# A change to a kernel

A Trainium2 kernel in raw Bass. Each change is traced through the code before it is run; then its result is given, and at the end why.

## The inputs

The reference program's inputs, by name, type and shape:

~~~text
L0_attn_hidden_states: float32 [1, 2048, 128]
L0_attn_Wq: float32 [128, 128]
L0_attn_Wk: float32 [128, 128]
L0_attn_Wv: float32 [128, 128]
L0_attn_Wg: float32 [128, 128]
L0_attn_Wo: float32 [128, 128]
L0_attn_lepe_w: float32 [128, 1, 5]
L0_attn_lepe_b: float32 [128]
L0_ffn_Wqkv: float32 [6, 128, 3072]
L0_ffn_q_scale: float32 [6, 64]
L0_ffn_k_scale: float32 [6, 64]
L0_ffn_Wo: float32 [6, 1024, 128]
L0_ffn_ln_g: float32 [6, 128]
L0_ffn_ln_b: float32 [6, 128]
L0_ffn_W1: float32 [6, 128, 682]
L0_ffn_b1: float32 [6, 682]
L0_ffn_W2: float32 [6, 341, 128]
L0_ffn_b2: float32 [6, 128]
~~~

## The kernel

This version passes the check below. Parts that the changes do not touch are left out, as marked.

~~~python
from contextlib import ExitStack
import concourse.bass as bass
import numpy as np
from concourse import mybir
F32 = mybir.dt.float32
F32R = mybir.dt.float32r
BF16 = mybir.dt.bfloat16
ALU = mybir.AluOpType
ACT = mybir.ActivationFunctionType
AX = mybir.AxisListType
P = 128
S = 2048
D = 128
T = 256
G = S // T
C = T // P
NCH = S // P
T1 = 512
G1 = S // T1
C1 = T1 // P
W = 32
NW = P // W
DEPTH = 6
N = DEPTH * G
H = 16
DH = 64
HALF = DH // 2
HQ = 4
HP = H // 2
INNER = H * DH
F = 341
FT = [(0, 128), (128, 128), (256, 85)]
KEYS = 2 * W
H1, DK = 8, 16
KLEPE = 5
NEG = -1e25
TINY = 1e-24
LN_EPS = 1e-5
QK_SCALE = 8.0
LG, LB, B1A, B1G, B2 = 0, 1, 2, 5, 8
VB, KB, QB = 0, 1, 2
HIGH = ("whv_done", "whk_done", "whq_done")
LOW = ("wlv_done", "wlk_done", "wlq_done")
PTB, WO, NORM, FF = 4, 5, 6, 7
SCHEDULE = """b_rcq a_mx0 a_xs+1 a_vs0 a_v0 a_v1 b_rq a_my0 a_x0 a_xh+1 b_scale0 a_rot0 a_vs1 a_y0 b_lnq b_max0 a_sqy0 b_rqt
    b_sub0 b_s0 a_rot1 b_nrm0 a_sqx0 a_mx1 b_s1 a_my1 a_x1 a_y1 c_xb a_sqy1 a_rl c_wo w_h0 b_s2 b_sum0 b_sub1
    a_norm0 a_xl+1 w_h1 a_sqx1 b_exp0 c_xs c_zl a_rck c_mu w_l0 b_s3 c_var b_nrm1 c_zsq a_halo a_x2 a_lnk a_rot2
    c_rs a_rot3 a_y2 a_rh a_sqy2 b_pt0 b_pto0 b_scale1 b_pt1 c_zh b_att0 w_l2 b_max1 b_att1 a_sp0 b_pto1 a_sqx2
    c_h0 c_zn b_exp1 a_mx2 a_sp1 a_my2 b_oto0 c_gelu0 b_sum1 b_wo a_x3 c_wl c_gelu1 a_kn0 b_pto2 c_h1 b_pt2 c_hm0
    a_y3 a_kn1 b_xb a_mx3 a_sqy3 a_sqx3 b_pt3 c_hm1 c_wh b_att2 c_h2 a_norm1 w_h2 a_my3 c_hm2 b_att3 b_pto3 c_down
    c_gelu2 c_fin w_l1 b_oto1""".split()
LAG = {"w": 0, "a": 0, "b": 1, "c": 2}
EARLY = """a_xs0 a_xh0 a_xl0 a_halo0 a_v0 a_vs0 a_v1 a_vs1 a_x0 a_y0 a_mx0 a_my0 a_sqy0 a_sqx0 a_rot0
    a_x1 a_y1 a_mx1 a_my1 a_sqy1 a_sqx1 a_rot1 a_norm0 a_sum0 a_rck0 a_lnk0 a_rh0 a_rl0 a_sp0 a_sp1 a_kn0 a_kn1
    a_x2 a_y2 a_mx2 a_my2 a_sqy2 a_sqx2 a_rot2""".split()
def part(token):
    name, plus = (token[:-2], 1) if token.endswith("+1") else (token, 0)
    return name.rstrip("0123456789"), int(name[-1]) if name[-1].isdigit() else 0, LAG[token[0]] - plus
def run(parts, tail):
    for it in range(-1, N + 2):
        for name, i, lag in map(part, SCHEDULE):
            early = it == lag and name + str(i) in EARLY
            if name in parts and 0 <= it - lag < N and not early:
                parts[name](it - lag, i)
        if it >= N:
            for g in range(G - 2) if it == N else (G - 2, G - 1):
                tail(g)
def constants():
    f32 = np.float32
    t = np.arange(S, dtype=f32)
    half = np.arange(0, DH, 2, dtype=f32)
    inv_freq = (f32(1.0) / f32(10000.0) ** (half / f32(DH))).astype(f32)
    freqs = (t[:, None] * inv_freq[None, :]).astype(f32)
    base = ((half + f32(0.4 * DH)) / f32(1.4 * DH)).astype(f32)
    scale = (base[None, :] ** ((t - S // 2) / (W // 2)).astype(f32)[:, None]).astype(f32)
    cos, sin = np.cos(freqs), np.sin(freqs)
    per_token = [cos * scale, sin * scale, cos / scale, sin / scale]
    rope = np.stack([np.concatenate([a.T] * HQ, 0) for a in per_token], 1).astype(f32)
    rope = np.ascontiguousarray(rope.reshape(P, 4, G, T).transpose(2, 0, 1, 3))
    both = lambda a: np.concatenate([a, a], 1)
    inv1 = (f32(1.0) / f32(10000.0) ** (np.arange(0, DK, 2, dtype=f32) / f32(DK))).astype(f32)
    fr1 = (t[:, None] * inv1[None, :]).astype(f32)
    c1, s1 = both(np.cos(fr1)), both(np.sin(fr1))
    s1[:, :DK // 2] *= -1
    rope1 = np.stack([c1, s1], 1).astype(f32).reshape(NCH, P, 2, DK).transpose(1, 0, 2, 3)
    a = np.arange(P) % W
    kk = np.arange(KEYS)
    seen = (kk[None, :] >= a[:, None]) & (kk[None, :] <= a[:, None] + W)
    first = seen & ~((np.arange(P)[:, None] < W) & (kk[None, :] < W))
    mask = np.where(np.stack([first, seen, np.roll(first, W, 0)], 1), 0.0, NEG)
    ind = np.zeros((P, W), f32)
    sel = np.zeros((P, HQ, P), f32)
    for hq in range(HQ):
        ind[hq * W:(hq + 1) * W, hq] = 1
        for q in range(HQ):
            sel[W * q + hq, q, hq * W:(hq + 1) * W] = 1
    blk = (np.arange(P)[:, None] // DK == np.arange(P)[None, :] // DK).astype(f32)
    return {
        "c_rope": rope,
        "c_rope1": np.ascontiguousarray(rope1),
        "c_mask": mask.astype(f32),
        "c_ident": np.eye(P, dtype=f32),
        "c_ind": ind,
        "c_sel": sel,
        "c_blk": blk,
    }
def program(nc, a):
    with ExitStack() as ctx:
        def sb(name, shape, dt=F32):
            return ctx.enter_context(nc.sbuf_tensor(name, shape, dt))
        def sem(name):
            return ctx.enter_context(nc.semaphore(name))
        ps = ctx.enter_context(nc.psum_tensor("ps", [P, 8, 512], F32))
        XA = sb("XA", [P, 1 + S])
        XB = sb("XB", [P, 1 + 2 * T])
        rope = sb("rope", [P, 2, 4, T])
        wh = sb("wh", [P, 3 * INNER], F32R)
        wl = sb("wl", [P, 3 * INNER], F32R)
        wo = sb("wo", [P, HP, D])
        w1h = sb("w1h", [P, 2 * F], F32R)
        w1l = sb("w1l", [P, 2 * F], F32R)
        w2 = sb("w2", [P, 3, D])
        veca = sb("veca", [P, 2, 4])
        vecc = sb("vecc", [P, 2, 9])
        KK = sb("KK", [P, HP * W + 2 * HP * T])
        Kh = KK[:, 0:HP * W].rearrange("p (h k) -> p h k", h=HP)
        Kb = KK[:, HP * W:HP * (W + T)].rearrange("p (h t) -> p h t", h=HP)
        Kt = KK[:, HP * (W + T):HP * (W + 2 * T)].rearrange("p (x q t) -> p x q t", x=2, q=HQ)
        def last_and_first(rows, h):
            step = HP * W + h * (T - W)
            return KK[rows, h * W:h * W + 2 * step].rearrange("p (a k) -> p a k", a=2)[:, :, 0:W]
        Qtb = sb("Qtb", [P, 2, 2, HQ, T])
        UV = sb("UV", [P, 2, 4, 2 * T])
        sq = sb("sq", [P, 2, 2, 2 * T])
        xs = sb("xs", [P, T])
        xh = sb("xh", [P, 2, T], F32R)
        xl = sb("xl", [P, 2, T], F32R)
        raw = sb("raw", [P, 3 * INNER])
        w1raw = sb("w1raw", [P, 2 * F])
        Vs = sb("Vs", [P, 2, C, 512])
        V2 = sb("V2", [P, 2, 4 * C, 512])
        E = sb("E", [P, C, HP, 2, KEYS])
        PT = sb("PT", [P, HP, P])
        OT = sb("OT", [P, C, HP, P])
        R = sb("R", [P, 2, T])
        Rh = sb("Rh", [P, T], F32R)
        Rl = sb("Rl", [P, T], F32R)
        rq = sb("rq", [P, C, HQ, HQ])
        mx = sb("mx", [P, C, H])
        rs = sb("rs", [P, C, H])
        ri = sb("ri", [P, C, H])
        zs = sb("zs", [P, T])
        zr = sb("zr", [P, T])
        zh = sb("zh", [P, T], F32R)
        zl = sb("zl", [P, T], F32R)
        hid = sb("hid", [P, 3, T])
        mask = sb("mask", [P, 3, KEYS], BF16)
        identb = sb("identb", [P, P], BF16)
        fourb = sb("fourb", [P, P], BF16)
        ident = sb("ident", [P, P])
        ind = sb("ind", [P, W])
        sel = sb("sel", [P, HQ, P], F32R)
        mean = sb("mean", [P, P])
        cen = sb("cen", [P, P])
        ln256 = sb("ln256", [P, 1])
        eps = sb("eps", [P, 1])
        zq = hid[:, 0, :]
        hf = D // 2
        V2flat = V2[:, :, :, :].rearrange("p a w n -> p (a w n)")
        xt = V2flat[:, 3 * S:4 * S].rearrange("p (c n) -> p c n", c=NCH)
        xn = V2flat[:, 0:S].rearrange("p (c n) -> p c n", c=NCH)
        w0 = 2 * S + 512
        wc = V2flat[:, w0:w0 + KLEPE * D].rearrange("p (i n) -> p i n", i=KLEPE)
        lrow = V2flat[:, w0 + KLEPE * D:w0 + 2 * KLEPE * D].rearrange("p (i n) -> p i n", i=KLEPE)
        xr = raw[:, 0:S].rearrange("p (c n) -> p c n", c=NCH)
        Qt = Qtb[:, 0, :, :, :]
        Qb = Qtb[:, 1, :, :, :].rearrange("p h j t -> p (h j) t")
        Qflat = Qtb[:, :, :, :, :].rearrange("p a h j t -> p (a h j t)")
        qT = Qflat[:, 0:S]
        wb = Qflat[:, S:S + 5 * P]
        kvs = Qflat[:, S + 5 * P:S + 6 * P]
        ksb = Qflat[:, S + 6 * P:S + 7 * P]
        blk = Qflat[:, S + 7 * P:S + 8 * P]
        lw = Qflat[:, S + 8 * P:S + 8 * P + KLEPE + 1]
        ksum = Qflat[:, S + 8 * P + 8:S + 8 * P + 9]
        vsum = Qflat[:, S + 8 * P + 9:S + 8 * P + 10]
        xsum = Qflat[:, S + 8 * P + 10:S + 8 * P + 11]
        seq = Qflat[:, S + 8 * P + 11:S + 8 * P + 12]
        rope1 = rope[:, 1, :, :].rearrange("p i t -> p (i t)")[:, 0:NCH * 2 * DK].rearrange("p (c a n) -> p c a n", c=NCH, a=2)
        stats = E[:, 0, 0:4, :, :].rearrange("p j r n -> p (j r n)")[:, 0:6 * NCH].rearrange("p (c n) -> p c n", c=NCH)
        mv = E[:, 0, 4:8, :, :].rearrange("p j r n -> p (j r n)")[:, 0:2 * NCH].rearrange("p (c n) -> p c n", c=NCH)
        rstd1 = OT[:, 0, 0, 0:NCH]
        Eflat = E[:, :, :, :, :].rearrange("p c j r k -> p (c j r k)")
        den, mix = Eflat[:, 0:T1], Eflat[:, T1:2 * T1]
        o1 = [Eflat[:, (2 + i) * T1:(3 + i) * T1] for i in range(2)]
        sqf = sq[:, :, :, :].rearrange("p a b n -> p (a b) n")
        Kst = KK[:, HP * (W + T):HP * (W + 2 * T)].rearrange("p (x t) -> p x t", x=HP)
        SEMS = """const_in x_in b1_in scratch_out out_done
            bn_done mv_done rs1_done xn_done xT_done qkv1_done u1_done qk1_done v1_done kv_done kvs_done
            qT_done xsum_done wc_done dn_done nm_done cp_done gt_done dv_done rd_done t1_done t2_done o1_done y1_done x1_done memset_done pool_set sel_done
            tab_in w_in w1_in veca_in wo_in w2_in vecc_in whv_done whk_done whq_done wlv_done wlk_done wlq_done w1h_done w1l_done xa_done xs_done xh_done xl_done
            vproj_done vs_done v2_in v2_halo k_in q_in proj_done sq_done mul_done rot_done norm_done rc_done ln_done r_done
            rh_done rl_done rkb_done khat_done k_halo rqt_done rq_done s_done e_done m_done sub_done p_done rs_done
            ri_done pt_done pts_done pn_done o_done ots_done wo_done xb_done cb_done z_act mu_done
            zsq_done var_done zln_done rstd_done zn_done zb_done zh_done zl_done h_done gelu_done hm_done w2_done
            fin_done fin_sum""".split()
        s = {name: sem(name) for name in SEMS}
        block = ctx.enter_context(nc.Block())
        @block.sync
        def _(e):
            e.dma_start(xt, a["x"].rearrange("(c p) n -> p c n", p=P)).then_inc(s["x_in"], 16)
            for dst, src in ((ident[:, :], a["c_ident"]), (Kst[:, 0:3, P:P + KEYS], a["c_mask"]),
                             (ind[:, :], a["c_ind"]), (Kst[:, 0:HQ, 0:P], a["c_sel"])):
                e.dma_start(dst, src).then_inc(s["const_in"], 16)
            for i, name in enumerate(("Wq", "Wk", "Wv", "Wg", "Wo")):
                e.dma_start(wb[:, i * P:(i + 1) * P], a[name]).then_inc(s["b1_in"], 16)
            e.dma_start(blk, a["c_blk"]).then_inc(s["b1_in"], 16)
            e.dma_start(lw, a["lepe"]).then_inc(s["b1_in"], 16)
            e.dma_start(lrow, a["lrow"]).then_inc(s["b1_in"], 16)
            e.dma_start(rope1, a["c_rope1"]).then_inc(s["b1_in"], 16)
            def weights_a(l):
                if l:
                    for low in LOW:
                        e.wait_ge(s[low], l)
                    e.wait_ge(s["mul_done"], (l - 1) * G * 16)
                e.dma_start(raw[:, :], a["Wqkv"][l]).then_inc(s["w_in"], 16)
                e.dma_start(veca[:, l % 2, :], a["veca"][l]).then_inc(s["veca_in"], 16)
            def weights_b(l):
                if l:
                    e.wait_ge(s["wo_done"], l * G * C)
                e.dma_start(wo[:, :, :], a["Wo2"][l]).then_inc(s["wo_in"], 16)
            def weights_c(l):
                if l:
                    e.wait_ge(s["w1l_done"], l)
                    e.wait_ge(s["xa_done"], l * G)
                e.dma_start(w1raw[:, :], a["W1"][l]).then_inc(s["w1_in"], 16)
                e.dma_start(vecc[:, l % 2, :], a["vecc"][l]).then_inc(s["vecc_in"], 16)
            def weights_d(l):
                if l:
                    e.wait_ge(s["w2_done"], l * G)
                e.dma_start(w2[:, :, :], a["W2"][l]).then_inc(s["w2_in"], 16)
            def tables(m):
                if m:
                    e.wait_ge(s["tab_in"], m * 16)
                if m == 1:
                    e.wait_ge(s["u1_done"], 3 * NCH)
                if m >= 2:
                    e.wait_ge(s["mul_done"], (m - 1) * 16)
                e.dma_start(rope[:, m % 2, :, :], a["c_rope"][m % G]).then_inc(s["tab_in"], 16)
            def windows(m):
                e.wait_ge(s["vs_done"], m * 4 + 4)
                if m:
                    e.wait_ge(s["v2_halo"], m * 32)
                if m >= 2:
                    e.wait_ge(s["o_done"], (m - 1) * C)
                for r in range(2):
                    for w in range(NW):
                        e.dma_start(V2[r * DH + W:(r + 1) * DH, m % 2, C * w:C * w + C, :],
                                    Vs[w * W:(w + 1) * W, r, :, :]).then_inc(s["v2_in"], 16)
                    for w in range(NW - 1):
                        e.dma_start(V2[r * DH:r * DH + W, m % 2, C * w + C:C * w + 2 * C, :],
                                    Vs[w * W:(w + 1) * W, r, :, :]).then_inc(s["v2_in"], 16)
                    e.dma_start(V2[r * DH:r * DH + W, m % 2, 1, :], Vs[P - W:P, r, 0, :]).then_inc(s["v2_in"], 16)
            def halo(m):
                e.wait_ge(s["v2_in"], (m + 1) * 256)
                if m:
                    e.wait_ge(s["o_done"], (m - 1) * C + 1)
                for r in range(2):
                    e.dma_start(V2[r * DH:r * DH + W, 1 - m % 2, 0, :],
                                V2[r * DH + W:(r + 1) * DH, m % 2, 4 * C - 1, :]).then_inc(s["v2_halo"], 16)
            def keys(m):
                e.wait_ge(s["khat_done"], m * 2 + 2)
                e.wait_ge(s["k_halo"], m + 1)
                if m:
                    e.wait_ge(s["s_done"], m * C)
                for hq in range(HQ):
                    for half in range(2):
                        p0, j0 = hq // 2 * DH + half * W, hq % 2 * HQ
                        e.dma_start(Kb[p0:p0 + W, j0:j0 + HQ, :],
                                    Kt[hq * W:(hq + 1) * W, half, :, :]).then_inc(s["k_in"], 16)
            def queries(m):
                e.wait_ge(s["rot_done"], m * 8 + 8)
                if m:
                    e.wait_ge(s["s_done"], m * C)
                for hq in range(HQ):
                    for half in range(2):
                        p0, j0 = hq // 2 * DH + half * W, hq % 2 * HQ
                        e.dma_start(Qb[p0:p0 + W, j0:j0 + HQ, :],
                                    Qt[hq * W:(hq + 1) * W, half, :, :]).then_inc(s["q_in"], 16)
            weights_a(0)
            weights_b(0)
            weights_c(0)
            weights_d(0)
            tables(0)
            tables(1)
            windows(0)
            keys(0)
            e.wait_ge(s["x1_done"], G1)
            e.dma_start(a["scratch"].rearrange("(c p) n -> p c n", p=P), xt).then_inc(s["scratch_out"], 16)
            for m in range(N):
                l, g = m // G, m % G
                if 0 < m < N - 1:
                    tables(m + 1)
                if g == 1 and l:
                    weights_b(l)
                if g == 2 and l:
                    weights_d(l)
                if m == 1:
                    e.wait_ge(s["scratch_out"], 16)
                if m:
                    windows(m)
                    keys(m)
                queries(m)
                halo(m)
                if g == 0 and l + 1 < DEPTH:
                    weights_a(l + 1)
                if g == 2 and l + 1 < DEPTH:
                    weights_c(l + 1)
            for low in LOW:
                e.wait_ge(s[low], DEPTH)
            e.dma_start(xr, a["scratch"].rearrange("(c p) n -> p c n", p=P)).then_inc(s["scratch_out"], 16)
            out = a["out"].rearrange("(c p) n -> p c n", p=P)
            for g in range(G):
                e.wait_ge(s["fin_sum"], g + 1)
                e.dma_start(out[:, g * C:(g + 1) * C, :], xr[:, g * C:(g + 1) * C, :]).then_inc(s["out_done"], 16)
            e.wait_ge(s["out_done"], 16 * G)
        @block.tensor
        def _(e):
            def mm(out, lhsT, rhs, start=True, stop=True, **kw):
                return e.matmul(out, lhsT, rhs, start=start, stop=stop, **kw)
            def mm3(out, hi, lo, mh, ml, start=True, stop=True):
                mm(out, hi, mh, start, False)
                mm(out, lo, mh, False, False)
                return mm(out, hi, ml, False, stop)
            e.wait_ge(s["const_in"], 64)
            e.wait_ge(s["memset_done"], 5)
            for g in range(G1):
                for c in range(C1):
                    e.wait_ge(s["xn_done"], g * C1 + c + 1)
                    ins = e.transpose(ps[:, g, c * P:(c + 1) * P], xn[:, g * C1 + c, :], ident[:, :])
                ins.then_inc(s["xT_done"], 1)
            e.wait_ge(s["b1_in"], 16 * 9)
            def kv_sums(c):
                e.wait_ge(s["qk1_done"], c + 1)
                e.wait_ge(s["v1_done"], c + 1)
                b = c % 2
                k_t = UV[:, b, 1, P:2 * P]
                mm(ps[:, 2, 0:P + 1], k_t, sqf[:, b, 0:P + 1], c == 0, c == NCH - 1)
                if c >= 4 and c % 2 == 0:
                    e.wait_ge(s["qT_done"], c // 2 - 1)
                e.transpose(ps[:, 4 + (c // 2) % 2, (c % 2) * P:(c % 2 + 1) * P], UV[:, b, 1, 0:P],
                            ident[:, :]).then_inc(s["kv_done"], 1)
            e.wait_ge(s["xa_done"], G)
            for c in range(NCH):
                if c >= 2:
                    e.wait_ge(s["u1_done"], 3 * (c - 1))
                    e.wait_ge(s["v1_done"], c - 1)
                mm(ps[:, c % 2, 0:2 * P], XA[:, 1 + c * P:1 + (c + 1) * P], wb[:, 0:2 * P])
                mm(ps[:, 6 + c % 2, 0:P], XA[:, 1 + c * P:1 + (c + 1) * P], wb[:, 2 * P:3 * P]).then_inc(s["qkv1_done"], 1)
                if c >= 1:
                    kv_sums(c - 1)
            kv_sums(NCH - 1)
            e.wait_ge(s["xsum_done"], 1)
            mm(ps[:, 2, P + 1:P + 2], wb[:, 2 * P:3 * P], xsum).then_inc(s["kv_done"], 1)
            e.wait_ge(s["u1_done"], 3 * NCH)
            e.wait_ge(s["v1_done"], NCH)
            def a_v(m, c):
                xs = slice(c * P, (c + 1) * P)
                if c == 0:
                    e.wait_ge(s["xl_done"], m + 1)
                if c == 0 and m % G == 0:
                    e.wait_ge(s["wlv_done"], m // G + 1)
                for r in range(2):
                    if c == 1:
                        e.wait_ge(s["vs_done"], m * 4 + r + 1)
                    elif m and r == 0:
                        e.wait_ge(s["sq_done"], m * 8)
                    elif m:
                        e.wait_ge(s["mul_done"], m * 16)
                    cols = slice(VB * INNER + r * 512, VB * INNER + (r + 1) * 512)
                    mm3(ps[:, r, :], xh[:, m % 2, xs], xl[:, m % 2, xs], wh[:, cols], wl[:, cols]).then_inc(s["vproj_done"], 1)
            def project(m, p, half):
                for i in range(2):
                    c0 = (KB if p < 2 else QB) * INNER + half * 512 + (2 * (p % 2) + i) * P
                    ins = mm3(ps[:, half, i * T:(i + 1) * T], wh[:, c0:c0 + P], wl[:, c0:c0 + P], xh[:, m % 2, :],
                              xl[:, m % 2, :])
                ins.then_inc(s["proj_done"], 1)
            def a_x(m, p):
                if p % 2 == 0 and m % G == 0:
                    e.wait_ge(s[LOW[KB + p // 2]], m // G + 1)
                if p == 0:
                    e.wait_ge(s["vs_done"], m * 4 + 3)
                elif p == (3 if m else 2):
                    e.wait_ge(s["khat_done"], m * 2 + 1)
                else:
                    e.wait_ge(s["sq_done"], m * 8 + 2 * p)
                project(m, p, 0)
            def a_y(m, p):
                if p == 0:
                    e.wait_ge(s["vs_done"], m * 4 + 4)
                elif p == (3 if m else 2):
                    e.wait_ge(s["khat_done"], m * 2 + 2)
                else:
                    e.wait_ge(s["mul_done"], m * 16 + 4 * p)
                project(m, p, 1)
            def a_norm(m, side):
                e.wait_ge(s["sq_done"], m * 8 + 4 * side + 4)
                if side:
                    e.wait_ge(s["rc_done"], m * 2 + 1)
                elif m:
                    e.wait_ge(s["rq_done"], m)
                for half in range(2):
                    for q in range(HQ):
                        ins = mm(ps[q * W:(q + 1) * W, NORM, side * T:(side + 1) * T], ind[:, :],
                                 sq[:, q // 2, half, q % 2 * T:(q % 2 + 1) * T], half == 0, half == 1,
                                 tile_position=(0, q * W))
                ins.then_inc(s["norm_done"], 1)
            def a_sp(m, i):
# ... lines 419 to 422 left out
                for x in range(2):
                    for b in range(2):
# ... lines 425 to 428 left out
                        q = 2 * b + i
                        rows = slice(q * W, (q + 1) * W)
                        ins = mm(ps[:, b, i * T:(i + 1) * T], sel[rows, q, :], (Rh, Rl)[x][rows, :], x == 0, x == 1,
                                 tile_position=(q * W, 0))
                ins.then_inc(s["rkb_done"], 1)
            def b_rqt(n, _):
                e.wait_ge(s["r_done"], n * 2 + 2)
                for c in range(C):
                    ins = e.transpose(ps[:, NORM, T + c * P:T + (c + 1) * P], R[:, 1, c * P:(c + 1) * P], ident[:, :])
                ins.then_inc(s["rqt_done"], 1)
            def b_s(n, i):
# ... lines 440 to 443 left out
                if i % 2 == 0:
# ... lines 445 to 448 left out
                    for r in range(2):
                        if i == 0 and r == 1:
                            e.wait_ge(s["k_in"], n * 128 + 128)
                        if chosen:
                            rows = slice(r * DH, r * DH + W)
                            mm(ps[:, 2 + r, :].rearrange("p (j k) -> p j k", j=HP), fourb[rows, :],
                               mask[rows, 1:2, :].broadcast_to([W, HP, KEYS]), True, False, skip_group_check=True,
                               tile_position=(r * DH, 0))
                            continue
                        for w in range(NW):
                            g = (w + r) % NW
                            rows = slice(g * W, (g + 1) * W)
                            mm(ps[w * W:(w + 1) * W, 2 + r, :].rearrange("p (j k) -> p j k", j=HP), identb[rows, rows],
                               mask[rows, 2 * r:2 * r + 1, :].broadcast_to([W, HP, KEYS]), True, False, skip_group_check=True,
# ... lines 463 to 465 left out
                for h in heads:
                    for r in range(2):
                        for w in range(NW):
                            c0 = c * P + w * W
                            rows = slice(r * DH, (r + 1) * DH)
                            k = Kb[rows, h, c0 - W:c0 + W].rearrange("p (a k) -> p a k", a=2) if c0 else last_and_first(rows, h)
                            ins = mm(ps[w * W:(w + 1) * W, 2 + r, h * KEYS:(h + 1) * KEYS].rearrange("p (a k) -> p a k", a=2),
# ... lines 473 to 493 left out
            def b_att(n, i):
                c, heads = i // 2, range(i % 2 * HQ, i % 2 * HQ + HQ)
                e.wait_ge(s["pts_done"], n * 4 + i + 1)
                for h in heads[::2]:
                    for w in range(NW):
                        for r, h in ((0, h), (1, h + 1), (0, h + 1), (1, h)):
                            rows = slice(r * DH, (r + 1) * DH)
                            ins = mm(ps[h % 2 * DH:(h % 2 + 1) * DH, 2 + r, h // 2 * P + w * W:h // 2 * P + (w + 1) * W],
                                     V2[rows, n % 2, C * w + c, h * DH:(h + 1) * DH], PT[rows, h, w * W:(w + 1) * W],
                                     tile_position=(r * DH, h % 2 * DH))
                if i % 2:
                    ins.then_inc(s["o_done"], 1)
            def out_proj(n, c):
                if c == 0 and n % G == 0:
                    e.wait_ge(s["wo_in"], n // G * 16 + 16)
                e.wait_ge(s["ots_done"], n * 4 + 2 * c + 2)
                for h in range(HP):
                    ins = mm(ps[:, WO, 0:P], wo[:, h, :], OT[:, c, h, :], h == 0, h == HP - 1)
                ins.then_inc(s["wo_done"], 1)
            def b_wo(n, _):
                out_proj(n, 0)
            def c_wo(j, _):
                out_proj(j, 1)
            def c_mu(j, _):
                e.wait_ge(s["z_act"], j * 2 + 2)
                mm(ps[:, WO, 0:T], cen[:, :], zs[:, :]).then_inc(s["mu_done"], 1)
            def c_var(j, _):
                e.wait_ge(s["zsq_done"], j + 1)
                mm(ps[:, WO, T:2 * T], mean[:, :], zq[:, :]).then_inc(s["var_done"], 1)
            def c_h(j, i):
                f0, width = FT[i]
                if i == 0:
                    e.wait_ge(s["zl_done"], j + 1)
                    e.wait_ge(s["xa_done"], G + j)
                    if j % G == 0:
                        e.wait_ge(s["w1l_done"], j // G + 1)
                else:
                    e.wait_ge(s["hm_done"], j * 3 + i)
# ... lines 532 to 535 left out
            def c_down(j, _):
                e.wait_ge(s["hm_done"], j * 3 + 3)
                if j % G == 0:
                    e.wait_ge(s["w2_in"], j // G * 16 + 16)
                for i, (_, width) in enumerate(FT):
                    ins = mm(ps[:, FF, 0:T], w2[0:width, i, :], hid[0:width, i, :], i == 0, i == 2)
                ins.then_inc(s["w2_done"], 1)
            def tail(g):
                e.wait_ge(s["xa_done"], DEPTH * G + g + 1)
                if g >= 2:
                    e.wait_ge(s["fin_sum"], g - 1)
                else:
                    e.wait_ge(s["sq_done"], N * 8)
                    e.wait_ge(s["mul_done"], N * 16)
                for c in range(C):
                    ins = e.transpose(ps[:, g % 2, c * P:(c + 1) * P], XA[:, 1 + g * T + c * P:1 + g * T + (c + 1) * P],
                                      ident[:, :])
                ins.then_inc(s["fin_done"], 1)
            def tokens_of(g):
                return slice(1 + g * T1, 1 + (g + 1) * T1)
            def m_sums(g):
                e.wait_ge(s["kvs_done"], 4)
                e.wait_ge(s["qT_done"], NCH // 2)
                if g:
                    e.wait_ge(s["dv_done"], g)
                mm(ps[:, 2, :], ksb, qT[:, g * T1:(g + 1) * T1]).then_inc(s["dn_done"], 1)
                if g:
                    e.wait_ge(s["t1_done"], g)
                mm(ps[:, 5, :], kvs, qT[:, g * T1:(g + 1) * T1]).then_inc(s["nm_done"], 1)
            def m_conv(g):
                e.wait_ge(s["wc_done"], 1)
                if g:
                    e.wait_ge(s["t2_done"], g)
                for k, i in enumerate((2, 0, 1, 3, 4)):
                    lo, hi = max(0, 2 - i - g * T1), min(T1, S + 2 - i - g * T1)
                    x0 = 1 + g * T1 + i - 2
                    ins = mm(ps[:, 3, lo:hi], wc[:, i, :], XA[:, x0 + lo:x0 + hi], k == 0, k == KLEPE - 1,
                             skip_group_check=True)
                ins.then_inc(s["cp_done"], 1)
            def m_gate(g):
                if g:
                    e.wait_ge(s["o1_done"], g)
                mm(ps[:, 4, :], wb[:, 3 * P:4 * P], XA[:, tokens_of(g)]).then_inc(s["gt_done"], 1)
            def m_out(g):
                e.wait_ge(s["o1_done"], g + 1)
                if g:
                    e.wait_ge(s["x1_done"], g)
                for c in range(C1):
                    ins = mm(ps[:, 7, c * P:(c + 1) * P], o1[g % 2][:, c * P:(c + 1) * P], wb[:, 4 * P:5 * P])
                ins.then_inc(s["y1_done"], 1)
# ... lines 586 to 617 left out
        def _(e):
# ... lines 619 to 639 left out
            for r in range(2):
                rows = slice(r * DH, r * DH + W)
                e.tensor_copy(fourb[rows, :].rearrange("p (g k) -> p g k", g=NW),
                              ident[rows, rows].unsqueeze(1).broadcast_to([W, NW, W])).then_inc(s["sel_done"], 1)
            e.tensor_scalar(cen[:, :], ident[:, :], -1.0 / D, None, ALU.add).then_inc(s["sel_done"], 1)
            for g in range(G1):
                e.wait_ge(s["xT_done"], g + 1)
                e.tensor_copy(XA[:, 1 + g * T1:1 + (g + 1) * T1], ps[:, g, :]).then_inc(s["xa_done"], 2)
            e.wait_ge(s["b1_in"], 16 * 9)
            hd = DK // 2
# ... lines 650 to 671 left out
            def m_ratio(g):
                e.wait_ge(s["dv_done"], g + 1)
                e.reciprocal(den, den).then_inc(s["rd_done"], 1)
                e.wait_ge(s["nm_done"], g + 1)
                e.wait_ge(s["rd_done"], g + 1)
                e.scalar_tensor_tensor(mix, ps[:, 5, :], vsum, den, ALU.add, ALU.mult).then_inc(s["t1_done"], 1)
            def m_mix(g):
                e.wait_ge(s["cp_done"], g + 1)
                e.wait_ge(s["t1_done"], g + 1)
                e.scalar_tensor_tensor(mix, ps[:, 3, :], lw[:, KLEPE:KLEPE + 1], mix, ALU.add, ALU.add).then_inc(s["t2_done"], 1)
                e.wait_ge(s["gt_done"], g + 1)
                e.wait_ge(s["t2_done"], g + 1)
                if g >= 2:
                    e.wait_ge(s["y1_done"], g - 1)
                e.tensor_tensor(o1[g % 2], ps[:, 4, :], mix, ALU.mult).then_inc(s["o1_done"], 1)
            def m_add(g):
                e.wait_ge(s["y1_done"], g + 1)
                xg = xt[:, g * C1:(g + 1) * C1, :]
                e.tensor_tensor(xg, ps[:, 7, :].rearrange("p (c n) -> p c n", c=C1), xg, ALU.add).then_inc(s["x1_done"], 1)
            def multiply(m, p, half):
                side, l = p // 2, m // G
                for i in range(2):
                    slot, table = ((0, 0), (1, 1), (2, 1), (3, 0))[2 * half + i]
                    t0 = (2 if side == 0 else 0) + table
                    e.scalar_tensor_tensor(UV[:, p % 2, slot, :].rearrange("p (i t) -> p i t", i=2),
                                           ps[:, half, :].rearrange("p (i t) -> p i t", i=2),
                                           veca[:, l % 2, 2 * side + half:2 * side + half + 1],
                                           rope[:, m % 2, t0:t0 + 1, :].broadcast_to([P, 2, T]), ALU.mult,
                                           ALU.mult).then_inc(s["mul_done"], 1)
            def a_mx(m, p):
                if p == 0:
                    e.wait_ge(s["tab_in"], m * 16 + 16)
                if p == 0 and m % G == 0:
                    e.wait_ge(s["veca_in"], m // G * 16 + 16)
                if m or p >= 2:
                    e.wait_ge(s["rot_done"], m * 8 + 2 * p - 2)
                e.wait_ge(s["proj_done"], m * 8 + 2 * p + 1)
                multiply(m, p, 0)
            def a_my(m, p):
                e.wait_ge(s["sq_done"], m * 8 + 2 * p + 1)
                multiply(m, p, 1)
            def clamp(step, side):
                e.wait_ge(s["norm_done"], step * 2 + side + 1)
                if step and side == 0:
                    e.wait_ge(s["rl_done"], step)
                elif step:
                    e.wait_ge(s["rqt_done"], step)
                e.tensor_scalar(R[:, side, :], ps[:, NORM, side * T:(side + 1) * T], TINY, None,
                                ALU.max).then_inc(s["rc_done"], 1)
            def a_rck(m, _):
                clamp(m, 0)
            def b_rcq(n, _):
                clamp(n, 1)
            def a_kn(m, b):
                e.wait_ge(s["rkb_done"], m * 2 + 2)
                e.wait_ge(s["rot_done"], m * 8 + 2 * b + 2)
                k = Kt[:, :, 2 * b:2 * b + 2, :]
                r = ps[:, b:b + 1, :].rearrange("p o (i t) -> p o i t", i=2)
                e.tensor_tensor(k, r.broadcast_to([P, 2, 2, T]), k, ALU.mult).then_inc(s["khat_done"], 1)
            def b_rq(n, _):
                e.wait_ge(s["rqt_done"], n + 1)
                rqt = ps[:, NORM, T:T + C * P].rearrange("p (c q r) -> p c r q", c=C, q=HQ)
                e.tensor_scalar(rq[:, :, :, :], rqt[:, :, 0:HQ, :], QK_SCALE, None, ALU.mult).then_inc(s["rq_done"], 1)
            def heads(x):
                return x.rearrange("p j r k -> p (j r) k")
            def b_scale(n, c):
                e.wait_ge(s["s_done"], n * C + c + 1)
                e.wait_ge(s["rq_done"], n + 1)
                if n:
                    e.wait_ge(s["pt_done"], (n - 1) * 4 + 2 * c + 2)
                by_row = rq[:, c].rearrange("p h q -> p (h q)").rearrange("p (r j) -> p r j", r=2)
                e.tensor_tensor(E[:, c].rearrange("p j r k -> p r j k"),
                                ps[:, 2:4, :].rearrange("p r (j k) -> p r j k", k=KEYS),
                                by_row.unsqueeze(3).broadcast_to([P, 2, HP, KEYS]), ALU.mult).then_inc(s["e_done"], 1)
            def b_max(n, c):
                e.wait_ge(s["e_done"], n * C + c + 1)
                e.tensor_reduce(mx[:, c], heads(E[:, c]), AX.X, ALU.max).then_inc(s["m_done"], 1)
            def b_sum(n, c):
                e.wait_ge(s["p_done"], n * C + c + 1)
                e.tensor_reduce(rs[:, c], heads(E[:, c]), AX.X, ALU.add).then_inc(s["rs_done"], 1)
                e.wait_ge(s["rs_done"], n * C + c + 1)
                e.reciprocal(ri[:, c], rs[:, c]).then_inc(s["ri_done"], 1)
            def residual(n, c):
                e.wait_ge(s["wo_done"], n * C + c + 1)
                x0 = 1 + n % 2 * T + c * P
                e.tensor_tensor(XB[:, x0:x0 + P], ps[:, WO, 0:P], XA[:, n % G * T + c * P + 1:n % G * T + (c + 1) * P + 1],
                                ALU.add).then_inc(s["xb_done"], 1)
                if c == 0 and n % G == 0:
                    e.memset(XB[:, 0:1], 0.0).then_inc(s["cb_done"], 1)
                elif c == 0 and n % 2 == 0:
                    e.wait_ge(s["xb_done"], n * C)
                    e.tensor_copy(XB[:, 0:1], XB[:, 2 * T:2 * T + 1]).then_inc(s["cb_done"], 1)
            def b_xb(n, _):
                residual(n, 0)
            def c_xb(j, _):
                residual(j, 1)
            def c_zn(j, _):
                e.wait_ge(s["rstd_done"], j + 1)
                if j % G == 0:
                    e.wait_ge(s["vecc_in"], j // G * 16 + 16)
                e.scalar_tensor_tensor(zs[:, :], ps[:, WO, 0:T], vecc[:, j // G % 2, LG:LG + 1], zr[:, :], ALU.mult,
                                       ALU.mult).then_inc(s["zn_done"], 1)
            def c_hm(j, i):
                width = FT[i][1]
                e.wait_ge(s["gelu_done"], j * 3 + i + 1)
                e.scalar_tensor_tensor(hid[0:width, i, :], ps[0:width, FF, T:2 * T],
                                       vecc[0:width, j // G % 2, B1A + i:B1A + i + 1], hid[0:width, i, :], ALU.add,
                                       ALU.mult).then_inc(s["hm_done"], 1)
            def c_fin(j, _):
                e.wait_ge(s["w2_done"], j + 1)
                e.wait_ge(s["xs_done"], min(j + 2, N) * 2)
                x0 = 1 + j % 2 * T
                e.scalar_tensor_tensor(XA[:, j % G * T + 1:j % G * T + T + 1], ps[:, FF, 0:T],
                                       vecc[:, j // G % 2, B2:B2 + 1], XB[:, x0:x0 + T], ALU.add,
                                       ALU.add).then_inc(s["xa_done"], 1)
            def tail(g):
                e.wait_ge(s["scratch_out"], 32)
                e.wait_ge(s["fin_done"], g + 1)
                xg = xr[:, g * C:(g + 1) * C, :]
                e.tensor_tensor(xg, ps[:, g % 2, 0:T].rearrange("p (c n) -> p c n", c=C), xg, ALU.add).then_inc(s["fin_sum"], 1)
            m_ratio(0)
            m_mix(0)
            m_ratio(1)
            a_mx(0, 0)
            a_my(0, 0)
            m_add(0)
            m_mix(1)
            m_ratio(2)
            a_mx(0, 1)
            a_my(0, 1)
            m_add(1)
            m_mix(2)
            m_ratio(3)
            a_rck(0, 0)
            m_add(2)
            a_kn(0, 0)
            a_kn(0, 1)
            m_mix(3)
            a_mx(0, 2)
            a_my(0, 2)
            m_add(3)
            run({"a_mx": a_mx, "a_my": a_my, "a_rck": a_rck, "b_rcq": b_rcq, "a_kn": a_kn, "b_rq": b_rq, "b_scale": b_scale,
                 "b_max": b_max, "b_sum": b_sum, "b_xb": b_xb, "c_xb": c_xb, "c_zn": c_zn,
                 "c_hm": c_hm, "c_fin": c_fin}, tail)
        @block.scalar
        def _(e):
            def act(out, in_, f=ACT.Copy, **kw):
                return e.activation(out, in_, f, **kw)
            def logarithm_and_exponential():
                e.preload_act_table_set("natural_log_exp_and_others")
            logarithm_and_exponential()
            e.wait_ge(s["mv_done"], NCH + 1)
            act(rstd1, rstd1, ACT.Ln).then_inc(s["rs1_done"], 1)
            e.wait_ge(s["rs1_done"], 1)
            act(rstd1, rstd1, ACT.Exp, scale=-0.5).then_inc(s["rs1_done"], 1)
            e.wait_ge(s["memset_done"], 5)
            e.wait_ge(s["pool_set"], 2)
            def high_parts(i):
                o = slice(i * INNER, (i + 1) * INNER)
                act(wh[:, o], raw[:, o]).then_inc(s[HIGH[i]], 1)
            e.wait_ge(s["w_in"], 16)
            for i in range(3):
                high_parts(i)
            e.wait_ge(s["xa_done"], G)
            act(Eflat[:, 0:S], XA[:, 1:1 + S], accum_out=xsum).then_inc(s["xsum_done"], 1)
            def q_transposed(pr):
                e.wait_ge(s["kv_done"], 2 * pr + 2)
                act(qT[:, pr * 2 * P:(pr + 1) * 2 * P], ps[:, 4 + pr % 2, 0:2 * P]).then_inc(s["qT_done"], 1)
            for c in range(NCH):
                e.wait_ge(s["qkv1_done"], c + 1)
                if c >= 2:
                    e.wait_ge(s["kv_done"], c - 1)
                act(sqf[:, c % 2, 0:P], ps[:, 6 + c % 2, 0:P]).then_inc(s["v1_done"], 1)
                if c >= 3 and c % 2 == 1:
                    q_transposed(c // 2 - 1)
            q_transposed(NCH // 2 - 1)
            e.wait_ge(s["w1_in"], 16)
            act(w1h[:, :], w1raw[:, :]).then_inc(s["w1h_done"], 1)
            def w_h(k, i):
                l = k // G + 1
                if k % G == G - 1 and l < DEPTH:
                    e.wait_ge(s["w_in"], l * 16 + 16)
                    if i == VB:
                        e.wait_ge(s["vproj_done"], k * 4 + 4)
                    else:
                        e.wait_ge(s["proj_done"], k * 8 + 4 * i)
                    high_parts(i)
            def c_wh(j, _):
                l = j // G + 1
                if j % G == G - 1 and l < DEPTH:
                    e.wait_ge(s["w1_in"], l * 16 + 16)
                    e.wait_ge(s["h_done"], j * 3 + 3)
                    act(w1h[:, :], w1raw[:, :]).then_inc(s["w1h_done"], 1)
            def a_xs(m, _):
                x0 = m % G * T
                e.wait_ge(s["xa_done"], m + 1)
                if m:
                    e.wait_ge(s["xl_done"], m)
                act(xs[0:hf, :], XA[0:hf, x0 + 1:x0 + 1 + T]).then_inc(s["xs_done"], 1)
                act(xs[hf:, :], XA[hf:, x0:x0 + T]).then_inc(s["xs_done"], 1)
            def a_xh(m, _):
                e.wait_ge(s["xs_done"], m * 2 + 2)
                if m >= 2:
                    e.wait_ge(s["proj_done"], (m - 1) * 8)
                act(xh[:, m % 2, :], xs[:, :]).then_inc(s["xh_done"], 1)
            def a_halo(m, _):
                if m % G:
                    e.wait_ge(s["k_in"], m * 128)
                    e.wait_ge(s["s_done"], (m - 1) * C + 1)
                    act(Kh[:, :, :], Kb[:, :, T - W:]).then_inc(s["k_halo"], 1)
            def a_vs(m, c):
                if c == 0 and m:
                    e.wait_ge(s["v2_in"], m * 256)
                for r in range(2):
                    e.wait_ge(s["vproj_done"], m * 4 + 2 * c + r + 1)
                    act(Vs[:, r, c, :], ps[:, r, :]).then_inc(s["vs_done"], 1)
            def a_sqy(m, p):
                e.wait_ge(s["proj_done"], m * 8 + 2 * p + 2)
                if m or p >= 2:
                    e.wait_ge(s["norm_done"], m * 2 + p // 2)
                act(sq[:, p % 2, 1, :], ps[:, 1, :], ACT.Square).then_inc(s["sq_done"], 1)
            def a_sqx(m, p):
                e.wait_ge(s["mul_done"], m * 16 + 4 * p + 2)
                act(sq[:, p % 2, 0, :], ps[:, 0, :], ACT.Square).then_inc(s["sq_done"], 1)
            def inverse_root(step, side):
                e.wait_ge(s["rc_done"], step * 2 + side + 1)
                act(R[:, side, :], R[:, side, :], ACT.Ln, scale=2.0 ** 16).then_inc(s["ln_done"], 1)
                e.wait_ge(s["ln_done"], step * 2 + side + 1)
                act(R[:, side, :], R[:, side, :], ACT.Exp, scale=-0.5, bias=ln256[:, 0:1]).then_inc(s["r_done"], 1)
            def a_lnk(m, _):
                inverse_root(m, 0)
            def b_lnq(n, _):
                inverse_root(n, 1)
            def a_rh(m, _):
                e.wait_ge(s["r_done"], m * 2 + 1)
                if m:
                    e.wait_ge(s["rkb_done"], m * 2)
                act(Rh[:, :], R[:, 0, :]).then_inc(s["rh_done"], 1)
            def b_exp(n, c):
                e.wait_ge(s["sub_done"], n * C + c + 1)
                act(E[:, c], E[:, c], ACT.Exp).then_inc(s["p_done"], 1)
            def b_pto(n, i):
                e.wait_ge(s["pt_done"], n * 4 + i + 1)
                if i % 2 == 0 and (i or n):
                    e.wait_ge(s["o_done"], n * C + i // 2)
                act(PT[:, i % 2 * HQ:i % 2 * HQ + HQ, :], ps[:, (PTB, WO)[i % 2], :]).then_inc(s["pts_done"], 1)
            def b_oto(n, c):
                for i in range(2):
                    if i == 0:
                        e.wait_ge(s["o_done"], n * C + c + 1)
                    if i == 0 and n:
                        e.wait_ge(s["wo_done"], (n - 1) * C + c + 1)
                    act(OT[:, c, 4 * i:4 * i + 4, :], ps[:, 2 + i, :]).then_inc(s["ots_done"], 1)
            def c_xs(j, _):
                x0 = j % 2 * T
                e.wait_ge(s["xb_done"], j * C + C)
                e.wait_ge(s["cb_done"], j // 2 + 1)
                if j:
                    e.wait_ge(s["zl_done"], j)
                act(zs[0:hf, :], XB[0:hf, x0 + 1:x0 + 1 + T]).then_inc(s["z_act"], 1)
                act(zs[hf:, :], XB[hf:, x0:x0 + T]).then_inc(s["z_act"], 1)
            def c_zsq(j, _):
                e.wait_ge(s["mu_done"], j + 1)
                act(zq[:, :], ps[:, WO, 0:T], ACT.Square).then_inc(s["zsq_done"], 1)
            def c_rs(j, _):
                e.wait_ge(s["var_done"], j + 1)
                act(zr[:, :], ps[:, WO, T:2 * T], ACT.Ln, bias=eps[:, 0:1]).then_inc(s["zln_done"], 1)
                e.wait_ge(s["zln_done"], j + 1)
                act(zr[:, :], zr[:, :], ACT.Exp, scale=-0.5).then_inc(s["rstd_done"], 1)
            def c_zh(j, _):
                e.wait_ge(s["zn_done"], j + 1)
                act(zs[:, :], zs[:, :], ACT.Identity, bias=vecc[:, j // G % 2, LB:LB + 1]).then_inc(s["zb_done"], 1)
                e.wait_ge(s["zb_done"], j + 1)
                act(zh[:, :], zs[:, :]).then_inc(s["zh_done"], 1)
            def c_gelu(j, i):
                width = FT[i][1]
                e.wait_ge(s["h_done"], j * 3 + i + 1)
                act(hid[0:width, i, :], ps[0:width, FF, 0:T], ACT.Gelu,
                    bias=vecc[0:width, j // G % 2, B1G + i:B1G + i + 1]).then_inc(s["gelu_done"], 1)
                if i == 2:
                    logarithm_and_exponential()
            def m_den(g):
                e.wait_ge(s["dn_done"], g + 1)
                if g:
                    e.wait_ge(s["t1_done"], g)
                act(den, ps[:, 2, :], ACT.Identity, bias=seq).then_inc(s["dv_done"], 1)
# ... lines 958 to 977 left out
        def _(e):
            e.memset(ln256[:, :], float(np.log(256.0))).then_inc(s["pool_set"], 1)
            e.memset(eps[:, :], LN_EPS).then_inc(s["pool_set"], 1)
            def low_parts(i):
                o = slice(i * INNER, (i + 1) * INNER)
                e.tensor_tensor(wl[:, o], raw[:, o], wh[:, o], ALU.subtract).then_inc(s[LOW[i]], 1)
            for i in range(3):
                e.wait_ge(s[HIGH[i]], 1)
                low_parts(i)
            e.wait_ge(s["b1_in"], 16 * 9)
            e.tensor_tensor(wc, lrow, wb[:, 2 * P:3 * P].unsqueeze(1).broadcast_to([P, KLEPE, D]), ALU.mult).then_inc(s["wc_done"], 1)
            e.wait_ge(s["w1h_done"], 1)
            e.tensor_tensor(w1l[:, :], w1raw[:, :], w1h[:, :], ALU.subtract).then_inc(s["w1l_done"], 1)
            def w_l(k, i):
                l = k // G + 1
                if k % G == G - 1 and l < DEPTH:
                    e.wait_ge(s[HIGH[i]], l + 1)
                    low_parts(i)
            def c_wl(j, _):
                l = j // G + 1
                if j % G == G - 1 and l < DEPTH:
                    e.wait_ge(s["w1h_done"], l + 1)
                    e.tensor_tensor(w1l[:, :], w1raw[:, :], w1h[:, :], ALU.subtract).then_inc(s["w1l_done"], 1)
            def a_xl(m, _):
                e.wait_ge(s["xh_done"], m + 1)
                e.tensor_tensor(xl[:, m % 2, :], xs[:, :], xh[:, m % 2, :], ALU.subtract).then_inc(s["xl_done"], 1)
            def a_halo(m, _):
                if m % G == 0:
                    if m:
                        e.wait_ge(s["s_done"], (m - 1) * C + 1)
                    e.memset(Kh[:, :, :], 0.0).then_inc(s["k_halo"], 1)
# ... lines 1009 to 1021 left out
            def a_rl(m, _):
                e.wait_ge(s["rh_done"], m + 1)
                e.tensor_tensor(Rl[:, :], R[:, 0, :], Rh[:, :], ALU.subtract).then_inc(s["rl_done"], 1)
            def b_sub(n, c):
                e.wait_ge(s["m_done"], n * C + c + 1)
                ev = E[:, c].rearrange("p j r k -> p (j r) k")
                e.tensor_tensor(ev, ev, mx[:, c].unsqueeze(2).broadcast_to([P, H, KEYS]), ALU.subtract).then_inc(s["sub_done"], 1)
            def c_zl(j, _):
                e.wait_ge(s["zh_done"], j + 1)
                e.tensor_tensor(zl[:, :], zs[:, :], zh[:, :], ALU.subtract).then_inc(s["zl_done"], 1)
            def b_nrm(n, c):
                e.wait_ge(s["ri_done"], n * C + c + 1)
                ev = E[:, c].rearrange("p j r k -> p (j r) k")
                e.tensor_tensor(ev, ev, ri[:, c].unsqueeze(2).broadcast_to([P, H, KEYS]), ALU.mult).then_inc(s["pn_done"], 1)
# ... lines 1036 to 1043 left out
def kernel(**inputs):
# ... lines 1045 to 1049 left out
    A = lambda k: inp["L0_attn_" + k]
    B = lambda k: inp["L0_ffn_" + k]
# ... lines 1052 to 1055 left out
    arrays["lepe"] = _np.concatenate([A("lepe_w").reshape(D, KLEPE), A("lepe_b").reshape(D, 1)], 1)
    wqkv = B("Wqkv").reshape(DEPTH, D, 3, INNER)
    by_half = lambda x: x.reshape(DEPTH, D, HQ, HQ, 2, HALF).transpose(0, 1, 4, 2, 3, 5).reshape(DEPTH, D, INNER)
    by_pair = lambda x: x.reshape(DEPTH, D, HQ, 2, 2, DH).transpose(0, 1, 3, 4, 2, 5).reshape(DEPTH, D, INNER)
    arrays["Wqkv"] = _np.concatenate([by_pair(wqkv[:, :, 2]), by_half(wqkv[:, :, 1]), by_half(wqkv[:, :, 0])], 2)
    arrays["W1"] = B("W1")
    arrays["Wo2"] = B("Wo").reshape(DEPTH, 2, 2, 2, 2, DH, D).transpose(0, 2, 5, 3, 4, 1, 6).reshape(DEPTH, P, HP, D)
    w2 = _np.zeros((DEPTH, 3 * P, D), _np.float32)
    w2[:, :F] = B("W2")
    arrays["W2"] = w2.reshape(DEPTH, 3, P, D).transpose(0, 2, 1, 3)
    halves = lambda x: _np.tile(x.reshape(DEPTH, 1, 2, HALF), (1, HQ, 1, 1)).transpose(0, 1, 3, 2).reshape(DEPTH, P, 2)
    arrays["veca"] = _np.concatenate([halves(B("k_scale")), halves(B("q_scale"))], 2)
    vecc = _np.zeros((DEPTH, P, 9), _np.float32)
    vecc[:, :, LG], vecc[:, :, LB], vecc[:, :, B2] = B("ln_g"), B("ln_b"), B("b2")
    for i, (f0, m) in enumerate(FT):
# ... lines 1071 to 1076 left out
    aps = {k: nc.dram_tensor("in_" + k, v.shape, _mybir.dt.from_np(v.dtype), kind="ExternalInput").ap()
           for k, v in arrays.items()}
    aps["out"] = nc.dram_tensor("out_0", (S, D), _mybir.dt.float32, kind="ExternalOutput").ap()
    aps["scratch"] = nc.dram_tensor("scratch", (S, D), _mybir.dt.float32, kind="Internal").ap()
# ... lines 1081 to 1084 left out
~~~

## The check

Each version is built for the chip and then run in the instruction-level simulator with its race detector on. The run must end, and the outputs must be finite and agree with the reference within bounds. A version can fail by a data race, a semaphore race, a deadlock, NaN or inf, wrong values, a read of memory that it has not written, or a refusal by the build. The simulator fills memory that was never written with NaN and refuses most reads of bytes that still belong to an earlier tile.

## Change 1, to the kernel above

~~~diff
--- before.py
+++ after.py
@@ -218,12 +218,14 @@
             e.dma_start(lw, a["lepe"]).then_inc(s["b1_in"], 16)
             e.dma_start(lrow, a["lrow"]).then_inc(s["b1_in"], 16)
             e.dma_start(rope1, a["c_rope1"]).then_inc(s["b1_in"], 16)
-            def weights_a(l):
+            def weights_a(l, i):
                 if l:
-                    for low in LOW:
-                        e.wait_ge(s[low], l)
+                    e.wait_ge(s[LOW[i]], l)
+                o = slice(i * INNER, (i + 1) * INNER)
+                e.dma_start(raw[:, o], a["Wqkv"][l][:, o]).then_inc(s["w_in"], 16)
+            def vectors_a(l):
+                if l:
                     e.wait_ge(s["mul_done"], (l - 1) * G * 16)
-                e.dma_start(raw[:, :], a["Wqkv"][l]).then_inc(s["w_in"], 16)
                 e.dma_start(veca[:, l % 2, :], a["veca"][l]).then_inc(s["veca_in"], 16)
             def weights_b(l):
                 if l:
@@ -287,7 +289,9 @@
                         p0, j0 = hq // 2 * DH + half * W, hq % 2 * HQ
                         e.dma_start(Qb[p0:p0 + W, j0:j0 + HQ, :],
                                     Qt[hq * W:(hq + 1) * W, half, :, :]).then_inc(s["q_in"], 16)
-            weights_a(0)
+            for i in range(3):
+                weights_a(0, i)
+            vectors_a(0)
             weights_b(0)
             weights_c(0)
             weights_d(0)
@@ -312,9 +316,10 @@
                     keys(m)
                 queries(m)
                 halo(m)
-                if g == 0 and l + 1 < DEPTH:
-                    weights_a(l + 1)
-                if g == 2 and l + 1 < DEPTH:
+                if g in (1, 2, 4) and l + 1 < DEPTH:
+                    weights_a(l + 1, (1, 2, 4).index(g))
+                if g == 3 and l + 1 < DEPTH:
+                    vectors_a(l + 1)
                     weights_c(l + 1)
             for low in LOW:
                 e.wait_ge(s[low], DEPTH)
@@ -829,8 +834,8 @@
             def high_parts(i):
                 o = slice(i * INNER, (i + 1) * INNER)
                 act(wh[:, o], raw[:, o]).then_inc(s[HIGH[i]], 1)
-            e.wait_ge(s["w_in"], 16)
             for i in range(3):
+                e.wait_ge(s["w_in"], 16 * i + 16)
                 high_parts(i)
             e.wait_ge(s["xa_done"], G)
             act(Eflat[:, 0:S], XA[:, 1:1 + S], accum_out=xsum).then_inc(s["xsum_done"], 1)
@@ -850,7 +855,7 @@
             def w_h(k, i):
                 l = k // G + 1
                 if k % G == G - 1 and l < DEPTH:
-                    e.wait_ge(s["w_in"], l * 16 + 16)
+                    e.wait_ge(s["w_in"], l * 48 + 16 * i + 16)
                     if i == VB:
                         e.wait_ge(s["vproj_done"], k * 4 + 4)
                     else:
~~~

### Trace

1. The diff, hunk by hunk.
 - `weights_a(l, i)` loads one third, `raw[:, o]`, from `a["Wqkv"][l][:, o]`; each third adds 16 to `w_in`. It waits only on `LOW[i]`.
 - `vectors_a(l)` takes over the `veca` load together with the `mul_done` wait.
 - The start of the sync queue issues `weights_a(0, 0..2)` and then `vectors_a(0)`.
 - In the main loop, the thirds go out at g = 1, 2, 4. `vectors_a` moves from g = 0 to g = 3, and `weights_c` from g = 2 to g = 3.
 - The first scalar loop waits `16 * i + 16` on `w_in` before each `high_parts(i)`.
 - `w_h` waits `l * 48 + 16 * i + 16`.

2. Shapes and operands. INNER is 1024, so `raw` is 3072 columns wide and the thirds are 0:1024, 1024:2048 and 2048:3072. Each DMA moves 128 partitions by 4 KiB, fp32 to fp32, from the sync queue. Nothing is cast and the last dim is contiguous. The destinations are disjoint. `high_parts(i)` and `low_parts(i)` use the same slice. No space is added. The operands are legal.

3. Overwriting `raw`. For l = 1, i = 0 the queue waits `wlv_done >= 1`. That increment sits on `low_parts(0)`, which reads `raw[:, o]` after `e.wait_ge(s[HIGH[i]], 1)`, so both readers of third 0 are finished. Thirds 1 and 2 use `wlk_done` and `wlq_done` in the order of `LOW`, which matches VB, KB, QB = 0, 1, 2. For l = 5 the wait is 5, met by the initial load and four `w_l` calls. The final `xr` load waits for `DEPTH` on all three. Writers follow readers here; this part holds.

4. The `veca` move. `vectors_a(l + 1)` waits `mul_done >= l * G * 16`, the end of all products of layer l - 1, which last used slot (l + 1) % 2. It is issued at m = 8l + 3, by which time the loop has long passed that point. The consumer, `a_mx` at p = 0 of m = 8(l + 1), waits `veca_in >= 16(l + 1) + 16`. One DMA per layer is in flight on that semaphore: vectors for l + 2 come only after `mul_done` of layer l + 1 work has advanced past the reader. Closed by those waits.

5. Does the new order on the sync queue block? `weights_c(1)` at m = 3 waits `w1l_done >= 1`, done at the start, and `xa_done >= 8`, also done. For l + 1 = 2 at m = 11 it waits `xa_done >= 16`, meaning `c_fin` for j = 0..7, counting G from the initial copies. With lag 2, j = 7 runs at it = 9. The reader `c_wh` is at j = 7, it = 9, so the load at m = 3 is early enough. The third issued at m = 4 comes before `w_h` at k = 7; the sync queue at m = 4 first passes `halo(4)`, which waits `o_done >= 7`, produced by n = 3 at it = 4. No cycle appears among the printed lines.

6. The totals on `w_in`. Layer 0 gives 48; layer 1 brings 96; layer l gives `l * 48 + 48` at its end. `w_h` with l = 1 waits 64, 80, 96 for i = 0, 1, 2. The arithmetic of the totals fits. For l = 5 the last wait is 288 = 6 * 48, which also fits.

7. What does a partial total prove? At the start the queue executes
 `for i in range(3): weights_a(0, i)`
 with l = 0, so there is no wait at all between the three. Three DMAs are in flight, all incrementing `w_in`. The scalar engine then does `e.wait_ge(s["w_in"], 16 * i + 16)`: 16, then 32, then 48.
 The Trainium skill's page "DMA: Bandwidth & Descriptors" states that a DMA's 16 increments come from up to 16 engines that finish independently, and that with two DMAs in flight on one semaphore an earlier count can be filled by the later DMA's early completions. For example, engines 0 to 7 may finish both third 0 and third 1 (8 + 8 = 16) while engines 8 to 15 have not landed their part of third 0. The value 16 is then reached with partitions 64 to 127 of `raw[:, 0:1024]` not written.

8. Could queue order close this? All three are on the sync queue. The same page says completion is not FIFO per issuing engine. One engine's ring does order its own strongly ordered increments, but nothing orders engine 8 of DMA 0 against engine 0 of DMA 1. So the wait for 16 can be met by increments of different DMAs, as can the wait for 32. Only 48 is a full total. No other wait on the scalar queue before `high_parts(0)` covers `w_in`: the printed ones are `mv_done`, `rs1_done`, `memset_done >= 5` and `pool_set >= 2`, none of which follows from the loads of `raw`.

9. How do other partial waits in the kernel avoid this? `tables(m)` starts with `e.wait_ge(s["tab_in"], m * 16)` before the next table is issued, so one DMA at a time counts on `tab_in`. `windows` is separated by `v2_in` waits for full 256 steps. `b1_in` is waited at its total, 16 * 9, in the printed lines. The old `w_in` had one DMA per layer. The new code has no counterpart of the `tab_in` wait for `w_in`.

10. The steady part. Thirds of layer 1 go out at m = 1, 2, 4. Between m = 1 and m = 2 the sync queue waits on `vs_done`, `khat_done`, `rot_done` and others, none of which depends on `w_in`. `w_h0` at k = 7 waits 64. In time the thirds will have landed.

11. Consequence for data. If 16 is met by mixed increments, `act(wh[:, o], raw[:, o])` reads bytes still being written; a data race or NaN would be the downstream form. The semaphore ambiguity is the cause: the wait itself can be met by several increments on any schedule, since the three DMAs are issued with nothing between them.

12. Weighing. Space, operand rules, buffer reuse and deadlock show no fault in printed lines. The left-out lines do not touch `w_in` as far as the printed diff shows. The certain fault is the first scalar wait, `w_in >= 16`, with three unordered DMAs incrementing. A detector of semaphore races should meet it at the start, ahead of a data race on `raw`, which is the second candidate. The forecast is a semaphore race on `w_in`.

Verdict before the run: it fails with a semaphore race (chance of passing: 7 in 100).

### Result

The version failed with a semaphore race.

~~~text
SemaphoreRace: Activation (I-28337) waits for semaphore $134 w_in >= 16, which can be met by SP (I-66) (incremented it to 16) and also by SP (I-68) (incremented it to 48): on hardware the wait may pass after either.
~~~

## Trying a fix

Steps 7 and 8 found this fault: `w_in >= 16` on Activation can be filled by I-66 or by the later I-68, whose count reaches 48. A repair must give each third its own count; three semaphores do that in the start loop and in `w_h` (step 10), and the thirds stay independent.

~~~diff
--- before.py
+++ after.py
@@ -40,4 +40,5 @@
 LG, LB, B1A, B1G, B2 = 0, 1, 2, 5, 8
 VB, KB, QB = 0, 1, 2
+LOADED = ("wv_in", "wk_in", "wq_in")
 HIGH = ("whv_done", "whk_done", "whq_done")
 LOW = ("wlv_done", "wlk_done", "wlq_done")
@@ -199,5 +200,5 @@
             bn_done mv_done rs1_done xn_done xT_done qkv1_done u1_done qk1_done v1_done kv_done kvs_done
             qT_done xsum_done wc_done dn_done nm_done cp_done gt_done dv_done rd_done t1_done t2_done o1_done y1_done x1_done memset_done pool_set sel_done
-            tab_in w_in w1_in veca_in wo_in w2_in vecc_in whv_done whk_done whq_done wlv_done wlk_done wlq_done w1h_done w1l_done xa_done xs_done xh_done xl_done
+            tab_in wv_in wk_in wq_in w1_in veca_in wo_in w2_in vecc_in whv_done whk_done whq_done wlv_done wlk_done wlq_done w1h_done w1l_done xa_done xs_done xh_done xl_done
             vproj_done vs_done v2_in v2_halo k_in q_in proj_done sq_done mul_done rot_done norm_done rc_done ln_done r_done
             rh_done rl_done rkb_done khat_done k_halo rqt_done rq_done s_done e_done m_done sub_done p_done rs_done
@@ -223,5 +224,5 @@
                     e.wait_ge(s[LOW[i]], l)
                 o = slice(i * INNER, (i + 1) * INNER)
-                e.dma_start(raw[:, o], a["Wqkv"][l][:, o]).then_inc(s["w_in"], 16)
+                e.dma_start(raw[:, o], a["Wqkv"][l][:, o]).then_inc(s[LOADED[i]], 16)
             def vectors_a(l):
                 if l:
@@ -836,5 +837,5 @@
                 act(wh[:, o], raw[:, o]).then_inc(s[HIGH[i]], 1)
             for i in range(3):
-                e.wait_ge(s["w_in"], 16 * i + 16)
+                e.wait_ge(s[LOADED[i]], 16)
                 high_parts(i)
             e.wait_ge(s["xa_done"], G)
@@ -856,5 +857,5 @@
                 l = k // G + 1
                 if k % G == G - 1 and l < DEPTH:
-                    e.wait_ge(s["w_in"], l * 48 + 16 * i + 16)
+                    e.wait_ge(s[LOADED[i]], l * 16 + 16)
                     if i == VB:
                         e.wait_ge(s["vproj_done"], k * 4 + 4)
~~~

Each load semaphore now gets one DMA per layer. The next load of a third waits on `LOW[i]`, whose increment follows `HIGH[i]` and so the earlier load wait; every count is a full total, 16 at the start and `l * 16 + 16` later. Two more semaphores make 106 in `SEMS`. Remaining risks are a left-out use of `w_in` and an ordering lost by moving `vectors_a` or `weights_c`; printed waits show neither, so passing is likely. Chance of passing: 90 in 100.

The patched version passed the check.

The run confirms that the thirds can be counted apart and that no left-out line needed `w_in`, one of the forecast's two open points; the patched version was not run on a chip. The patch cures the fault: each wait proves one whole load. It adds no wait and keeps the split; it takes two more semaphores. The try's "must give each third its own count" is too strong: one semaphore could also do if each load were waited for before the next is issued, or if every reader waited for the layer's full total (neither was run). The start loop and `w_h` were patched together, so the pass does not show whether `w_h` had the fault too.

## Why change 1 failed

The message says that the wait can be met by more than one increment. For these DMA increments the deciding rule is the detector's: one that the wait does not count must be ordered after that wait, or after the increments it counts. The start loads of thirds 1 and 2, which `w_in >= 16` does not count, are ordered after neither, as `if l:` skips their only wait. The Trainium skill's page "DMA: Bandwidth & Descriptors" gives the hardware reason.

Before the change `w_in` had one DMA per layer, and the next one waited for all of `LOW`.

By that page a chip can be harmed too: `act(wh[:, o], raw[:, o])` may read stale partitions (not run).

The trace in hindsight. The trace's forecast was right, and by the true cause. Steps 7 and 8 decided it.

Step 4 reaches a true order by the wrong wait: `vectors_a(l + 2)` waits `(l + 1) * G * 16`, the products of layers 0 to l only. What puts it past the reader is `keys(8 * (l + 1))` earlier on the sync queue, whose `khat_done` the vector queue raises after that `a_mx`.

Step 10 is false in "none of which depends on `w_in`": `vs_done` follows `wlv_done`, which follows layer 0's `w_in`. A fault in `w_h` is not named by the message (not run alone). The patched version has one load in flight per semaphore.

The result settles the order doubt of step 12.

To carry over. When one DMA is split into several that count on the same semaphore, check every wait for a partial total. It is safe if each increment that it does not count is ordered after the wait, or after the increments that it counts. Otherwise wait for the full total, or give each DMA its own semaphore.
